# Attention phase: row maxima computed two query blocks ahead, with a two-slot q/k ring and the max rows copied by the scalar engine

A Trainium2 kernel in raw Bass, reviewed for correctness before it was run.

## The reference

~~~python
import numpy as np
import jax
import jax.numpy as jnp
def _softmax(x, axis=-1):
    return jax.nn.softmax(x, axis=axis)
def _gelu(x):
    return jax.nn.gelu(x, approximate=True)
def _silu(x):
    return jax.nn.silu(x)
def _sigmoid(x):
    return jax.nn.sigmoid(x)
def _layernorm(x, axis=-1, eps=1e-05):
    m = jnp.mean(x, axis=axis, keepdims=True)
    v = jnp.var(x, axis=axis, keepdims=True)
    return (x - m) / jnp.sqrt(v + eps)
def _scatter_add(tgt, idx, src, axis=0):
    return tgt.at[idx].add(src)
def _segment_sum(src, seg, n):
    return jax.ops.segment_sum(src, seg, n)
kernel_name = 'mk_prb_d1_jaxref_r4_5b9f2b'
def setup_inputs(seed: int=0):
    np.random.seed(seed)
    _w = jnp.asarray
    def _L0_attn_setup():
        import jax, jax.numpy as jnp
        import numpy as np
        HIDDEN = 256
        HEADS = 16
        HEAD_DIM = HIDDEN // HEADS
        SCALE = HEAD_DIM ** (-0.5)
        key = jax.random.key(seed)
        ks = jax.random.split(key, 9)
        init = 1.0 / np.sqrt(HIDDEN)
        hidden_states = jax.random.normal(ks[0], (8, 256, HIDDEN), dtype=jnp.float32)
        def lin(k):
            kw, kb = jax.random.split(k)
            W = jax.random.uniform(kw, (HIDDEN, HIDDEN), jnp.float32, -init, init)
            b = jax.random.uniform(kb, (HIDDEN,), jnp.float32, -init, init)
            return (W, b)
        Wq, bq = lin(ks[1])
        Wk, bk = lin(ks[2])
        Wv, bv = lin(ks[3])
        Wo, bo = lin(ks[4])
        return {'hidden_states': hidden_states, 'Wq': Wq, 'bq': bq, 'Wk': Wk, 'bk': bk, 'Wv': Wv, 'bv': bv, 'Wo': Wo, 'bo': bo}
    _L0_attn_in = _L0_attn_setup()
    def _L0_ffn_setup():
        import jax, jax.numpy as jnp
        import numpy as np
        import math
        GOLDEN_CENTER = 1.0 / math.e
        GOLDEN_LOWER = 0.5 - math.log(4.0 / 3.0)
        GOLDEN_UPPER = 0.5
        B, T, D = (4, 512, 256)
        E = 8
        I = 1024 // (E // 2)
        def _routing_weights(x, Wr, temperature):
            inh = jax.nn.sigmoid(x @ Wr / temperature)
            in_zone = (inh >= GOLDEN_LOWER) & (inh <= GOLDEN_UPPER)
            dist = jnp.abs(inh - GOLDEN_CENTER)
            w = jnp.exp(-dist / 0.1) * in_zone.astype(x.dtype)
            wsum = w.sum(axis=-1, keepdims=True)
            no_expert = wsum < 1e-08
            fb = jnp.exp(-dist / 0.3)
            _, top2 = jax.lax.top_k(fb, 2)
            fb_mask = jax.nn.one_hot(top2, E, dtype=x.dtype).sum(axis=-2)
            fb_w = fb * fb_mask
            fb_w = fb_w / jnp.clip(fb_w.sum(axis=-1, keepdims=True), 1e-08)
            w = jnp.where(no_expert, fb_w, w)
            wsum = w.sum(axis=-1, keepdims=True)
            return w / jnp.clip(wsum, 1e-08)
        key = jax.random.key(seed)
        k = jax.random.split(key, 6)
        s_d = 1.0 / math.sqrt(D)
        s_i = 1.0 / math.sqrt(I)
        return {'x': jax.random.normal(k[0], (B, T, D), jnp.float32), 'Wg': jax.random.normal(k[1], (E, D, I), jnp.float32) * s_d, 'Wu': jax.random.normal(k[2], (E, D, I), jnp.float32) * s_d, 'Wd': jax.random.normal(k[3], (E, I, D), jnp.float32) * s_i, 'Wr': jax.random.normal(k[4], (D, E), jnp.float32) * s_d, 'temperature': jnp.ones((1,), jnp.float32)}
    _L0_ffn_in = _L0_ffn_setup()
    _d = {'L0_attn_hidden_states': _L0_attn_in['hidden_states'], 'L0_attn_Wq': _L0_attn_in['Wq'], 'L0_attn_bq': _L0_attn_in['bq'], 'L0_attn_Wk': _L0_attn_in['Wk'], 'L0_attn_bk': _L0_attn_in['bk'], 'L0_attn_Wv': _L0_attn_in['Wv'], 'L0_attn_bv': _L0_attn_in['bv'], 'L0_attn_Wo': _L0_attn_in['Wo'], 'L0_attn_bo': _L0_attn_in['bo'], 'L0_ffn_Wg': _L0_ffn_in['Wg'], 'L0_ffn_Wu': _L0_ffn_in['Wu'], 'L0_ffn_Wd': _L0_ffn_in['Wd'], 'L0_ffn_Wr': _L0_ffn_in['Wr'], 'L0_ffn_temperature': _L0_ffn_in['temperature']}
    _x0 = _d['L0_attn_hidden_states']
    _d['L0_attn_hidden_states'] = jax.random.normal(jax.random.fold_in(jax.random.key(seed), 1), (2, 4096, 256), dtype=_x0.dtype)
    del _x0
    return _d
def reference(L0_attn_hidden_states, L0_attn_Wq, L0_attn_bq, L0_attn_Wk, L0_attn_bk, L0_attn_Wv, L0_attn_bv, L0_attn_Wo, L0_attn_bo, L0_ffn_Wg, L0_ffn_Wu, L0_ffn_Wd, L0_ffn_Wr, L0_ffn_temperature):
    def _L0_attn_ref(hidden_states, Wq, bq, Wk, bk, Wv, bv, Wo, bo):
        import jax, jax.numpy as jnp
        import numpy as np
        HIDDEN = 256
        HEADS = 16
        HEAD_DIM = HIDDEN // HEADS
        SCALE = HEAD_DIM ** (-0.5)
        b, s, d = hidden_states.shape
        q = (hidden_states @ Wq.T + bq).reshape(b, s, HEADS, HEAD_DIM)
        k = (hidden_states @ Wk.T + bk).reshape(b, s, HEADS, HEAD_DIM)
        v = (hidden_states @ Wv.T + bv).reshape(b, s, HEADS, HEAD_DIM)
        q = q * SCALE
        scores = jnp.einsum('bqhd,bkhd->bhqk', q, k)
        probs = jax.nn.softmax(scores.astype(jnp.float32), axis=-1).astype(scores.dtype)
        out = jnp.einsum('bhqk,bkhd->bqhd', probs, v).reshape(b, s, d)
        return out @ Wo.T + bo
    def _L0_ffn_ref(x, Wg, Wu, Wd, Wr, temperature):
        import jax, jax.numpy as jnp
        import numpy as np
        import math
        GOLDEN_CENTER = 1.0 / math.e
        GOLDEN_LOWER = 0.5 - math.log(4.0 / 3.0)
        GOLDEN_UPPER = 0.5
        B, T, D = (4, 512, 256)
        E = 8
        I = 1024 // (E // 2)
        def _routing_weights(x, Wr, temperature):
            inh = jax.nn.sigmoid(x @ Wr / temperature)
            in_zone = (inh >= GOLDEN_LOWER) & (inh <= GOLDEN_UPPER)
            dist = jnp.abs(inh - GOLDEN_CENTER)
            w = jnp.exp(-dist / 0.1) * in_zone.astype(x.dtype)
            wsum = w.sum(axis=-1, keepdims=True)
            no_expert = wsum < 1e-08
            fb = jnp.exp(-dist / 0.3)
            _, top2 = jax.lax.top_k(fb, 2)
            fb_mask = jax.nn.one_hot(top2, E, dtype=x.dtype).sum(axis=-2)
            fb_w = fb * fb_mask
            fb_w = fb_w / jnp.clip(fb_w.sum(axis=-1, keepdims=True), 1e-08)
            w = jnp.where(no_expert, fb_w, w)
            wsum = w.sum(axis=-1, keepdims=True)
            return w / jnp.clip(wsum, 1e-08)
        weights = _routing_weights(x, Wr, temperature)
        gate = jnp.einsum('btd,edi->beti', x, Wg)
        up = jnp.einsum('btd,edi->beti', x, Wu)
        h = jax.nn.silu(gate) * up
        e_out = jnp.einsum('beti,eid->betd', h, Wd)
        out = jnp.einsum('bte,betd->btd', weights, e_out)
        return out
    x = L0_attn_hidden_states
    xn = _layernorm(x, axis=-1)
    x = x + _L0_attn_ref(xn, L0_attn_Wq, L0_attn_bq, L0_attn_Wk, L0_attn_bk, L0_attn_Wv, L0_attn_bv, L0_attn_Wo, L0_attn_bo) + _L0_ffn_ref(xn, L0_ffn_Wg, L0_ffn_Wu, L0_ffn_Wd, L0_ffn_Wr, L0_ffn_temperature)
    return x
_drawn_inputs = setup_inputs
def setup_inputs(seed=0):
    import zlib
    import numpy as np
    out = dict(_drawn_inputs(seed))
    spreads = {}
    factors = {'L0_attn_Wq': 8.0,
     'L0_attn_bq': 8.0,
     'L0_attn_Wk': 8.0,
     'L0_attn_bk': 64.0,
     'L0_attn_Wv': 6.714,
     'L0_attn_bv': 2.761,
     'L0_attn_bo': 3.59}
    for name, (base, spread) in spreads.items():
        noise = np.random.default_rng([zlib.crc32(name.encode()), seed]).standard_normal(out[name].shape)
        drawn = base * np.exp(spread * noise) if base else spread * noise
        out[name] = jnp.asarray(drawn.astype(out[name].dtype))
    for name, factor in factors.items():
        out[name] = (out[name] * factor).astype(out[name].dtype)
    return out
~~~

## The kernel before

This version passed the check below.

Parts that the change does not touch are left out, as marked.

~~~python
import concourse.bass as bass
from concourse import mybir
from contextlib import ExitStack
F32 = mybir.dt.float32
BF16 = mybir.dt.bfloat16
F32R = mybir.dt.float32r
ALU = mybir.AluOpType
ACT = mybir.ActivationFunctionType
AX = mybir.AxisListType
P = 128
B, S, D = 2, 4096, 256
H, HD = 16, 16
E, FI = 8, 256
TOK = B * S
KC = D // P
GT = 512
NG = TOK // GT
TPG = GT // P
NT = TOK // P
HEADS = B * H
QB = S // GT
KB = S // P
QUAD = 4
QUADS = KB // QUAD
MAXW = 1024
MAXU = S // MAXW
UNITS = TPG * MAXU
PAIRS = ((0, 0), (0, 1), (1, 0), (1, 1), (0, 2), (2, 0))
ROWS = len(PAIRS) * HD
ROWSM = ROWS + 2
VC = 32
PRING = 2 * QUAD
SCALE = HD ** -0.5
EPS = 1e-5
CENTER, LOWER, UPPER = 0.36787944117144233, 0.5 - 0.28768207245178085, 0.5
TINY = 1e-8
DMA = 16
def tools(nc, ctx):
    def sb(name, shape, dt):
        return ctx.enter_context(nc.sbuf_tensor(name, shape, dt))
    def pb(name, shape, dt):
        return ctx.enter_context(nc.psum_tensor(name, shape, dt))
    def sem(name):
        return ctx.enter_context(nc.semaphore(name))
    return sb, pb, sem
def wait_alone(engine, sem, value, passed):
    engine.wait_ge(sem, value)
    engine.sem_inc(passed, 1)
def product(nc, out, lhs, rhs, low_low=False):
    terms = [(a, b) for k in range(len(lhs)) for a, b in ((0, 0), (0, 1), (1, 0)) + (((1, 1),) if low_low else ())]
    terms = [(k, a, b) for k in range(len(lhs)) for a, b in terms[:len(terms) // len(lhs)]]
# ... lines 52 to 54 left out
def setup_phase(nc, a, c):
    with ExitStack() as ctx:
# ... lines 57 to 73 left out
        experts = ("Wg", "Wu", "Wd")
        def load_experts(engine, n):
            engine.dma_start(raw[n][:, :, :, :], a[experts[n]].rearrange("e (c p) i -> p e c i", p=P)).then_inc(s_raw[n], DMA)
        @block.sync
        def _(sp):
            for n, name in enumerate(("Wq", "Wk", "Wv", "Wo")):
                sp.dma_start(wnat[:, n, :, :], a[name].rearrange("(c p) i -> p c i", p=P)).then_inc(s_w, DMA)
            sp.dma_start(bq[:, :], a["bq"].rearrange("(c p) -> p c", p=P), allow_slow_non_contiguous=True).then_inc(s_small, DMA)
            sp.dma_start(c.bk[:, :], a["bk"].rearrange("(c p) -> p c", p=P), allow_slow_non_contiguous=True).then_inc(s_small, DMA)
            sp.dma_start(c.bv[:, :], a["bv"].partition_broadcast(P)).then_inc(s_small, DMA)
            sp.dma_start(c.bo[:, :], a["bo"].partition_broadcast(P)).then_inc(s_small, DMA)
# ... lines 85 to 109 left out
        @block.scalar
        def _(act):
            for n in range(3):
                load_experts(act, n)
            for u in range(3 * KC):
                act.wait_ge(s_t, u + 1)
                nc.scalar.activation(c.wT[u // KC][0][:, u % KC, :], psT[u % 2][:, 0:D], ACT.Identity).then_inc(s_high, 1)
            for n in range(3):
                act.wait_ge(s_raw[n], DMA)
                for e0 in (0, E // 2):
                    nc.scalar.activation(c.experts[0][:, n, e0:e0 + E // 2, :, :], raw[n][:, e0:e0 + E // 2, :, :], ACT.Identity).then_inc(s_ehigh, 1)
        @block.vector
        def _(dve):
# ... lines 123 to 140 left out
            for n in range(3):
                for half, e0 in enumerate((0, E // 2)):
                    e1 = E - 2 if n == 2 and e0 else e0 + E // 2
                    dve.wait_ge(s_ehigh, 2 * n + half + 1)
                    nc.vector.tensor_tensor(c.experts[1][:, n, e0:e1, :, :], raw[n][:, e0:e1, :, :], c.experts[0][:, n, e0:e1, :, :],
                                            ALU.subtract).then_inc(s_const, 1)
MISC = (("x", 0, "dve"), ("x", 1, "dve"), ("route", 0, "dve"), ("q", 0, "act"), ("q", 1, "act"),
        ("k", 0, "act"), ("k", 1, "act"), ("v", 0, "dve"), ("v", 1, "dve"))
MISC_AFTER = {1: (0, 1), 2: (2,), 3: (3, 4), 5: (5, 6), 7: (7, 8)}
MISC_ACT = sum(m[2] == "act" for m in MISC)
MISC_DVE = len(MISC) - MISC_ACT
SPLITS = 2 * KC
LINKS = 25
def emptied(n):
    return sum(m[2] == MISC[n][2] for m in MISC[:n + 1])
def token_phase(nc, a, c):
    with ExitStack() as ctx:
        sb, pb, sem = tools(nc, ctx)
        x_in = [sb(f"x_in{i}", [P, TPG, D], F32) for i in range(2)]
        base = [sb(f"base{i}", [P, TPG, D], F32) for i in range(2)]
        xn = sb("xn", [P, TPG, D], F32)
        xT = [[sb(f"xT{i}{hl}", [P, KC, GT], F32R) for hl in range(2)] for i in range(2)]
        full = [sb(f"full{i}", [P, GT], F32) for i in range(2)]
        rest = [sb(f"rest{i}", [P, GT], F32) for i in range(2)]
        part = [sb(f"part{i}", [P, 3, GT], BF16) for i in range(2)]
        gated = [sb(f"gated{i}", [P, GT], F32) for i in range(2)]
        hraw = [sb(f"hraw{i}", [P, GT], F32) for i in range(2)]
        hid = [[sb(f"hid{i}{hl}", [P, KC, GT], F32R) for hl in range(2)] for i in range(2)]
        v_sb = [sb(f"v_sb{i}", [P, 2, D], F32) for i in range(2)]
        stats = sb("stats", [P, TPG, 6], F32)
# ... lines 171 to 177 left out
        misc = [pb(f"misc{i}", [P, 512], F32) for i in range(2)]
        gate = [pb(f"gate{i}", [P, GT], F32) for i in range(2)]
        up = [pb(f"up{i}", [P, GT], F32) for i in range(2)]
        down = [pb(f"down{i}", [P, 2, D], F32) for i in range(2)]
        x_loaded = [sem(f"x_loaded{i}") for i in range(2)]
# ... lines 183 to 205 left out
        vchain = sem("vector_chain")
        passed = sem("passed")
        block = ctx.enter_context(nc.Block())
        def rolled(engine, before, body):
            before()
            with engine.Fori(0, NG // 2 - 1) as gg:
                body(2 * gg, 0, False, True)
                body(2 * gg + 1, 1, False, True)
            body(NG - 2, 0, False, False)
            body(NG - 1, 1, True, False)
        def tokens_of(dram, g):
            return dram[bass.ds(g * GT, GT), :].rearrange("(t p) d -> p t d", p=P)
        @block.sync
        def _(sp):
            def load(g, par):
                sp.dma_start(x_in[par][:, :, :], tokens_of(a["x"], g)).then_inc(x_loaded[par], DMA)
            def store_parts(g):
                for u in range(SPLITS):
                    w, half = divmod(u, KC)
                    wait_alone(sp, parts_ready, g * SPLITS + u + 1 + 2, passed)
                    sp.dma_start(c.parts_d[w, :, half * P:(half + 1) * P, bass.ds(g * GT, GT)].rearrange("r p t -> p r t"),
                                 part[u % 2][:, :, :]).then_inc(parts_stored[u % 2], DMA)
            def store_v(g):
                for i in range(2):
                    wait_alone(sp, misc_dve, g * MISC_DVE + emptied(len(MISC) - 2 + i), passed)
                    sp.dma_start(c.v_d[bass.ds(g * GT + 2 * i * P, 2 * P), :].rearrange("(t p) d -> p t d", p=P),
                                 v_sb[i][:, :, :]).then_inc(v_stored[i], DMA)
            def before():
                for i in range(2):
                    sp.sem_inc(base_stored[i], DMA)
                    sp.sem_inc(parts_stored[i], DMA)
                    sp.sem_inc(v_stored[i], DMA)
                load(0, 0)
                load(1, 1)
                store_parts(0)
                store_v(0)
            def body(g, par, last, more):
                if more:
                    sp.wait_ge(xn_done, g + 1)
                    wait_alone(sp, base_init, g + 1, passed)
                    load(g + 2, par)
                if not last:
                    store_parts(g + 1)
                    store_v(g + 1)
                wait_alone(sp, down_used, (g + 1) * E * 2 + 2, passed)
                sp.dma_start(tokens_of(c.base_d, g), base[par][:, :, :]).then_inc(base_stored[par], DMA)
            rolled(sp, before, body)
            for i in range(2):
                sp.wait_ge(base_stored[i], (NG // 2 + 1) * DMA)
                sp.wait_ge(parts_stored[i], (SPLITS // 2 * NG + 1) * DMA)
                sp.wait_ge(v_stored[i], (NG + 1) * DMA)
        def pieces(pair, c0=0, cols=None):
            return [[v[:, k, c0:c0 + cols if cols else None] for v in pair] for k in range(KC)]
        def tile_of(pair, t):
            return pieces(pair, t * P, P)
        @block.tensor
        def _(pe):
            def misc_unit(g, par, n, first):
                kind, i, _ = MISC[n]
                if n >= 2:
                    prev = n - 2
                    pe.wait_ge(misc_act if MISC[prev][2] == "act" else misc_dve,
                               g * (MISC_ACT if MISC[prev][2] == "act" else MISC_DVE) + emptied(prev))
                elif not first:
                    pe.wait_ge(misc_dve, (g - 1) * MISC_DVE + emptied(len(MISC) - 2 + n))
# ... lines 271 to 275 left out
                elif kind == "route":
                    pe.wait_ge(misc_dve, g * MISC_DVE + KC)
                    for t in range(TPG):
                        last = product(nc, bank[:, t * E:(t + 1) * E], tile_of(xT[par], t), pieces(c.wr), low_low=True)
                elif kind in "qk":
                    last = product(nc, bank[:, :], pieces(c.wT["qk".index(kind)], i * P, P), pieces(xT[par]))
                else:
                    for j in range(2):
                        last = product(nc, bank[:, j * D:(j + 1) * D], tile_of(xT[par], 2 * i + j), pieces(c.wT[2]))
# ... lines 285 to 302 left out
            def before():
                for n in range(len(MISC)):
                    misc_unit(0, 0, n, True)
            def body(g, par, last, more):
                for e in range(E):
# ... lines 308 to 310 left out
                    if not last:
                        for n in MISC_AFTER.get(e, ()):
                            misc_unit(g + 1, 1 - par, n, False)
                down_proj(g, E - 1)
            rolled(pe, before, body)
        @block.scalar
        def _(act):
            def root(g):
                act.wait_ge(stats_done, g + 1)
                nc.scalar.activation(std[:, :], mv[:, :, 1], ACT.Sqrt, bias=c.eps[:, 0:1]).then_inc(std_done, 1)
            def misc_unit(g, par, n):
                kind, i, _ = MISC[n]
                if kind == "route":
                    act.wait_ge(misc_dve, g * MISC_DVE + emptied(n))
                    nc.scalar.activation(rt[:, 1, :, :], rt[:, 0, :, :], ACT.Exp, scale=-1.0).then_inc(exp_given, 1)
                    act.wait_ge(dist_ready, g + 1)
                    nc.scalar.activation(rt[:, 6, :, :], rt[:, 5, :, :], ACT.Exp, scale=-1.0 / 0.1).then_inc(exp_given, 1)
                    nc.scalar.activation(rt[:, 7, :, :], rt[:, 5, :, :], ACT.Exp, scale=-1.0 / 0.3).then_inc(exp_given, 1)
                    return
                if kind == "v":
                    return
                act.wait_ge(misc_full, g * len(MISC) + n + 1)
                bank = misc[(par * len(MISC) + n) % 2]
                if kind == "x":
                    nc.scalar.activation(xT[par][0][:, i, :], bank[:, :], ACT.Identity).then_inc(xh_ready, 1)
                    return
                u = (0 if kind == "q" else KC) + i
                bias, scale = (c.bqs, SCALE) if kind == "q" else (c.bk, 1.0)
                act.wait_ge(rest_ready, g * SPLITS + u + 1)
                nc.scalar.activation(full[u % 2][:, :], bank[:, :], ACT.Identity, bias=bias[:, i:i + 1], scale=scale)
                act.wait_ge(parts_stored[u % 2], (g * (SPLITS // 2) + u // 2 + 1) * DMA)
                nc.scalar.activation(part[u % 2][:, 0, :], bank[:, :], ACT.Identity, bias=bias[:, i:i + 1],
                                     scale=scale).then_inc(misc_act, 1)
            def before():
# ... lines 345 to 347 left out
            def body(g, par, last, more):
                for e in range(E):
                    for half in range(KC):
                        act.wait_ge(gu_full, (g * E + e) * KC + half + 1)
                        nc.scalar.activation(gated[half][:, :], gate[half][:, :], ACT.Silu).then_inc(silu_done, 1)
                    for half in range(KC):
                        act.wait_ge(hid_ready, (g * E + e) * KC + half + 1 + 2)
                        nc.scalar.activation(hid[e % 2][0][:, half, :], hraw[half][:, :], ACT.Identity).then_inc(hh_ready, 1)
                    if not last:
                        if e == 0:
                            root(g + 1)
                        for n in MISC_AFTER.get(e, ()):
                            misc_unit(g + 1, 1 - par, n)
            rolled(act, before, body)
        @block.gpsimd
        def _(pool):
# ... lines 364 to 369 left out
            def misc_unit(g, n):
                kind, i, _ = MISC[n]
                if kind in ("q", "k"):
                    u = (0 if kind == "q" else KC) + i
                    wait_alone(pool, rest_ready, g * SPLITS + u + 1 + 2, passed)
                    nc.gpsimd.tensor_copy(part[u % 2][:, 1, :], rest[u % 2][:, :]).then_inc(second_ready, 1)
                    pool.wait_ge(second_ready, g * SPLITS + u + 1)
# ... lines 377 to 397 left out
        def _(dve):
# ... lines 399 to 401 left out
            def norm(g, par, first):
# ... lines 403 to 405 left out
                ins.then_inc(vchain, 1)
                wait_alone(dve, vchain, g * LINKS + 1, passed)
                for t in range(TPG):
                    ins = nc.vector.bn_aggr(mv[:, t, :], stats[:, t, :])
# ... lines 410 to 465 left out
            def misc_unit(g, par, n):
# ... lines 467 to 476 left out
                elif kind in ("q", "k"):
                    u = (0 if kind == "q" else KC) + i
                    dve.wait_ge(misc_act, g * MISC_ACT + emptied(n))
                    dve.wait_ge(parts_ready, g * SPLITS + u + 1)
# ... lines 481 to 500 left out
            def before():
                dve.sem_inc(rest_ready, 2)
                dve.sem_inc(hid_ready, 2)
                dve.sem_inc(down_used, 2)
                norm(0, 0, True)
                for n in range(len(MISC)):
                    misc_unit(0, 0, n)
            def body(g, par, last, more):
                for e in range(E):
                    for half in range(KC):
                        dve.wait_ge(silu_done, (g * E + e) * KC + half + 1)
                        dve.wait_ge(hl_ready, (g * E + e) * KC + half + 1)
                        nc.vector.tensor_tensor(hraw[half][:, :], gated[half][:, :], up[half][:, :], ALU.mult).then_inc(hid_ready, 1)
                    if e:
                        add_expert(g, par, e - 1)
                    if not last:
                        if e == 0:
                            norm(g + 1, 1 - par, False)
                        for n in MISC_AFTER.get(e, ()):
                            misc_unit(g + 1, 1 - par, n)
                add_expert(g, par, E - 1)
            rolled(dve, before, body)
def attention_phase(nc, a, c):
    with ExitStack() as ctx:
        sb, pb, sem = tools(nc, ctx)
        RING = 3
        kr = sb("kr", [P, RING * S], BF16)
        qr = sb("qr", [P, RING * S], BF16)
        pr = sb("pr", [P, PRING, GT], F32)
        v_all = sb("v_all", [P, NT, D], F32)
        vst = [sb(f"vst{i}", [P, KB - QUAD, VC], F32) for i in range(2)]
        vtail = sb("vtail", [P, QUAD, VC], F32)
        oT = sb("oT", [P, GT], F32)
        mx = sb("mx", [P, TPG, MAXU], F32)
        nm = sb("nm", [P, TPG], F32)
        nmp = sb("nmp", [P, TPG, 2], BF16)
        osum = sb("osum", [P, TPG, HD + 1], F32)
        rden = sb("rden", [P, TPG], F32)
        sc = [pb(f"sc{i}", [P, MAXW], F32) for i in range(2)]
        st = [pb(f"st{i}", [P, GT], F32) for i in range(2)]
        pv = pb("pv", [P, GT], F32)
        post = pb("post", [P, GT], F32)
        loaded = [sem(f"loaded{i}") for i in range(2)]
        v_loaded = sem("v_loaded")
        v_cols = sem("v_columns_set")
        ones_set = sem("ones_set")
        sc_full = sem("sc_full")
        sc_read = sem("sc_read")
        nmp_ready = sem("nmp_ready")
        mt_full = sem("mt_full")
        m_rows = sem("m_rows")
        st_full = sem("st_full")
        exp_done = sem("exp_done")
        pv_done = sem("pv_done")
        pv_read = sem("pv_read")
        o_full = sem("o_full")
        o_read = sem("o_read")
        v_ready = sem("v_ready")
        vt_ready = sem("vt_ready")
        passed = sem("passed_a")
        max_chain, out_chain = sem("max_chain"), sem("out_chain")
        LOADS = 2 * len(PAIRS)
        block = ctx.enter_context(nc.Block())
        def rolled(engine, slot):
            slot(0, 0, 0, False, False, True)
            with engine.Fori(1, QB) as qb:
                slot(0, qb, 0, True, True, True)
            with engine.Fori(0, HEADS // 2 - 1) as i:
                with engine.Fori(0, QB) as qb:
                    slot(2 * i + 1, qb, 1, True, True, True)
                with engine.Fori(0, QB) as qb:
                    slot(2 * i + 2, qb, 0, True, True, True)
            slot(HEADS - 1, 0, 1, True, True, False)
            with engine.Fori(1, QB) as qb:
                slot(HEADS - 1, qb, 1, True, False, False)
        def ring(stage):
            return (stage % RING) * S
        @block.sync
        def _(sp):
            def load(n, par):
                h, tok = n % H, (n // H) * S
                for w, dst in ((0, qr), (1, kr)):
                    for i, pair in enumerate(PAIRS):
                        sp.dma_start(dst[i * HD:(i + 1) * HD, bass.ds(ring(n), S)],
                                     c.parts_d[w, pair[w], bass.ds(h * HD, HD), bass.ds(tok, S)]).then_inc(loaded[par], DMA)
            def reload(n, par):
                wait_alone(sp, st_full, (n - RING + 1) * QB * KB, passed)
                load(n, par)
            load(0, 0)
            sp.dma_start(v_all[:, :, :], c.v_d.rearrange("(t p) d -> p t d", p=P)).then_inc(v_loaded, DMA)
            load(1, 1)
            sp.wait_ge(loaded[0], LOADS * DMA)
            load(2, 0)
            with sp.Fori(0, (HEADS - RING - 1) // 2) as i:
                reload(2 * i + RING, 1)
                reload(2 * i + RING + 1, 0)
            reload(HEADS - 1, 1)
        @block.gpsimd
        def _(pool):
            def v_of(n, k0, k1):
                return v_all[:, bass.ds((n // H) * KB + k0, k1 - k0), bass.ds((n % H) * HD, HD)]
            def tail(n):
                nc.gpsimd.tensor_copy(vtail[:, :, 0:HD], v_of(n, KB - QUAD, KB)).then_inc(vt_ready, 1)
            def main(n, par):
                nc.gpsimd.tensor_copy(vst[par][:, :, 0:HD], v_of(n, 0, KB - QUAD)).then_inc(v_ready, 1)
            for v in (vst[0], vst[1], vtail):
                nc.gpsimd.memset(v[:, :, HD:HD + 1], 1.0).then_inc(v_cols, 1)
                nc.gpsimd.memset(v[:, :, HD + 1:VC], 0.0).then_inc(v_cols, 1)
            pool.wait_ge(v_loaded, DMA)
            main(0, 0)
            tail(0)
            main(1, 1)
            def stage(n, par):
                wait_alone(pool, pv_done, n * QB * QUADS + 2, passed)
                tail(n)
                main(n + 1, 1 - par)
            with pool.Fori(0, HEADS // 2 - 1) as i:
                stage(2 * i + 1, 1)
                stage(2 * i + 2, 0)
            pool.wait_ge(pv_done, (HEADS - 1) * QB * QUADS + 2)
            tail(HEADS - 1)
        @block.tensor
        def _(pe):
            def max_unit(stage, qb, u):
                t, k = divmod(u, MAXU)
                n = (stage * QB + qb) * UNITS + u
                pe.wait_ge(sc_read, n + 1)
                for j in range(MAXW // GT):
                    last = nc.tensor.matmul(sc[u % 2][:, j * GT:(j + 1) * GT],
                                            qr[0:ROWS, bass.ds(ring(stage) + qb * GT + t * P, P)],
                                            kr[0:ROWS, bass.ds(ring(stage) + k * MAXW + j * GT, GT)], start=True, stop=True)
                last.then_inc(sc_full, 1)
            def max_rows(n):
                pe.wait_ge(nmp_ready, n + 1)
                for t in range(TPG):
                    last = nc.tensor.matmul(post[ROWS:ROWSM, t * P:(t + 1) * P], nmp[:, t, :], c.identb[:, :], start=True, stop=True)
                last.then_inc(mt_full, 1)
            def scores(stage, qb, kb):
                n = (stage * QB + qb) * KB + kb
                pe.wait_ge(exp_done, n + 1)
                nc.tensor.matmul(st[kb % 2][:, :], kr[0:ROWSM, bass.ds(ring(stage) + kb * P, P)],
                                 qr[0:ROWSM, bass.ds(ring(stage) + qb * GT, GT)], start=True, stop=True).then_inc(st_full, 1)
            def times_v(quad, v, exps):
                pe.wait_ge(exp_done, exps + 2)
                for j in range(QUAD):
                    last = nc.tensor.matmul(pv[VC * j:VC * (j + 1), :], v[:, j, :], pr[:, (quad % 2) * QUAD + j, :],
                                            start=(quad == 0), stop=(quad == QUADS - 1))
                last.then_inc(pv_done, 1)
            def out_back(s):
                pe.wait_ge(pv_read, s + 1)
                for t in range(TPG):
                    last = nc.tensor.transpose(post[:, t * P:(t + 1) * P], oT[:, t * P:(t + 1) * P], c.ident[:, :])
                last.then_inc(o_full, 1)
            pe.sem_inc(pv_done, 2)
            pe.wait_ge(v_cols, 6)
            pe.wait_ge(ones_set, 1)
            pe.wait_ge(loaded[0], LOADS * DMA)
            with pe.Fori(0, QB) as qb:
                for u in range(UNITS):
                    max_unit(0, qb, u)
                max_rows(qb)
            def slot(stage, qb, par, pending_out, pending_max, maxima):
                s = stage * QB + qb
                pe.wait_ge(m_rows, s + 1)
                if maxima:
                    pe.wait_ge(loaded[1 - par], ((stage + 1) // 2 + 1) * LOADS * DMA)
                for quad in range(QUADS):
                    scores(stage, qb, 4 * quad)
                    scores(stage, qb, 4 * quad + 1)
                    if maxima:
                        max_unit(stage + 1, qb, 2 * quad)
                        max_unit(stage + 1, qb, 2 * quad + 1)
                    scores(stage, qb, 4 * quad + 2)
                    scores(stage, qb, 4 * quad + 3)
                    if quad == 0 and pending_out:
                        pe.wait_ge(vt_ready, (s - 1) // QB + 1)
                        times_v(QUADS - 1, vtail, s * KB)
                    if quad == 1:
                        pe.wait_ge(v_ready, stage + 1)
                        if pending_out:
                            pe.wait_ge(pv_read, s)
                    if quad:
                        times_v(quad - 1, vst[par][:, (quad - 1) * QUAD:quad * QUAD, :], s * KB + quad * QUAD)
                    if quad == 2 and pending_out:
                        if pending_max:
                            pe.wait_ge(m_rows, s + QB - 1)
                        else:
                            pe.wait_ge(m_rows, HEADS * QB)
                            pe.wait_ge(o_read, s - 1)
                        out_back(s - 1)
                    if quad == 4 and pending_max:
                        pe.wait_ge(o_read, s)
                        max_rows(s + QB - 1)
            rolled(pe, slot)
            pe.wait_ge(vt_ready, HEADS)
            times_v(QUADS - 1, vtail, HEADS * QB * KB)
            pe.wait_ge(o_read, HEADS * QB - 1)
            out_back(HEADS * QB - 1)
        @block.scalar
        def _(act):
            act.sem_inc(exp_done, 2)
            def sums_read(s):
                act.wait_ge(pv_done, (s + 1) * QUADS + 2)
                nc.scalar.activation(oT[:, :], pv[:, :], ACT.Identity).then_inc(pv_read, 1)
            def slot(stage, qb, par, pending_out, pending_max, maxima):
                s = stage * QB + qb
                for kb in range(KB):
                    if kb % QUAD == 0:
                        act.wait_ge(pv_done, s * QUADS + kb // QUAD + 1)
                    act.wait_ge(st_full, s * KB + kb + 1)
                    nc.scalar.activation(pr[:, kb % PRING, :], st[kb % 2][:, :], ACT.Exp).then_inc(exp_done, 1)
                    if kb == QUAD and pending_out:
                        sums_read(s - 1)
            rolled(act, slot)
            sums_read(HEADS * QB - 1)
        @block.vector
        def _(dve):
            dve.sem_inc(sc_read, 2)
            dve.sem_inc(out_chain, 1)
            nc.vector.memset(kr[ROWS:ROWSM, :], 1.0).then_inc(ones_set, 1)
            def step(instruction, s, value):
                instruction.then_inc(s, 1)
                dve.wait_ge(s, value)
            def max_unit(n, u):
                dve.wait_ge(sc_full, n * UNITS + u + 1)
                nc.vector.reduce_max(mx[:, u // MAXU, u % MAXU:u % MAXU + 1], sc[u % 2][:, :], AX.X).then_inc(sc_read, 1)
            def maxima_done(n):
                dve.wait_ge(sc_read, (n + 1) * UNITS + 2)
                step(nc.vector.tensor_reduce(nm[:, :], mx[:, :, :], AX.X, ALU.max, negate=True), max_chain, 2 * n + 1)
                step(nc.vector.tensor_copy(nmp[:, :, 0], nm[:, :]), max_chain, 2 * n + 2)
                nc.vector.tensor_tensor(nmp[:, :, 1], nm[:, :], nmp[:, :, 0], ALU.subtract).then_inc(nmp_ready, 1)
            def rows_kept(n):
                dve.wait_ge(mt_full, n + 1)
                nc.vector.tensor_copy(qr[ROWS:ROWSM, bass.ds(ring(n // QB) + (n % QB) * GT, GT)],
                                      post[ROWS:ROWSM, :]).then_inc(m_rows, 1)
            def output_kept(s):
                stage, qb = s // QB, s % QB
                dve.wait_ge(out_chain, 2 * s + 1)
                dve.wait_ge(o_full, s + 1)
                o = post[:, :].rearrange("p (t j v) -> p t v j", t=TPG, v=VC)[:, :, 0:HD + 1, :]
                step(nc.vector.tensor_reduce(osum[:, :, :], o, AX.X, ALU.add), o_read, s + 1)
                step(nc.vector.reciprocal(rden[:, :], osum[:, :, HD]), out_chain, 2 * s + 2)
                nc.vector.tensor_tensor(c.attn[:, bass.ds((stage // H) * KB + qb * TPG, TPG), bass.ds((stage % H) * HD, HD)],
                                        osum[:, :, 0:HD], rden[:, :].unsqueeze(2).broadcast_to([P, TPG, HD]),
                                        ALU.mult).then_inc(out_chain, 1)
            with dve.Fori(0, QB) as qb:
                for u in range(UNITS):
                    max_unit(qb, u)
                maxima_done(qb)
                rows_kept(qb)
            def slot(stage, qb, par, pending_out, pending_max, maxima):
                s = stage * QB + qb
                for quad in range(QUADS):
                    if maxima:
                        max_unit(s + QB, 2 * quad)
                        max_unit(s + QB, 2 * quad + 1)
                    if quad == 2 and pending_out:
                        output_kept(s - 1)
                    if quad == 4 and pending_max:
                        rows_kept(s + QB - 1)
                if maxima:
                    maxima_done(s + QB)
            rolled(dve, slot)
            output_kept(HEADS * QB - 1)
def output_phase(nc, a, c):
    with ExitStack() as ctx:
        sb, pb, sem = tools(nc, ctx)
        base = [sb(f"o_base{i}", [P, TPG, D], F32) for i in range(2)]
        att = [sb(f"att{i}", [P, TPG, D], F32) for i in range(2)]
        attT = [sb(f"attT{i}", [P, KC, GT], F32) for i in range(2)]
        tp = [[pb(f"tp{i}{k}", [P, GT], F32) for k in range(KC)] for i in range(2)]
        ob = [[pb(f"ob{i}{k}", [P, 2, D], F32) for k in range(2)] for i in range(2)]
        passed = sem("passed_o")
        base_in = [sem(f"base_in{i}") for i in range(2)]
        stored = [sem(f"stored{i}") for i in range(2)]
        att_ready = sem("att_ready")
        tp_full = sem("tp_full")
        attT_ready = sem("attT_ready")
        ob_full = sem("ob_full")
        sum_ready = sem("sum_ready")
        block = ctx.enter_context(nc.Block())
        def tokens_of(dram, g):
            return dram[bass.ds(g * GT, GT), :].rearrange("(t p) d -> p t d", p=P)
        def rolled(engine, body):
            with engine.Fori(0, NG // 2 - 1) as gg:
                body(2 * gg, 0, True)
                body(2 * gg + 1, 1, True)
            body(NG - 2, 0, True)
            body(NG - 1, 1, False)
        @block.sync
        def _(sp):
            def load(g, par):
                wait_alone(sp, stored[par], (g // 2 + 1) * DMA, passed)
                sp.dma_start(base[par][:, :, :], tokens_of(c.base_d, g)).then_inc(base_in[par], DMA)
            def body(g, par, more):
                if more:
                    load(g + 1, 1 - par)
                wait_alone(sp, sum_ready, g + 1 + 2, passed)
                sp.dma_start(tokens_of(a["out"], g), base[par][:, :, :]).then_inc(stored[par], DMA)
            sp.sem_inc(stored[0], DMA)
            sp.sem_inc(stored[1], DMA)
            load(0, 0)
            rolled(sp, body)
            for i in range(2):
                sp.wait_ge(stored[i], (NG // 2 + 1) * DMA)
        @block.gpsimd
        def _(pool):
            def body(g, par, more):
                wait_alone(pool, attT_ready, g * KC + 2, passed)
                nc.gpsimd.tensor_copy(att[par][:, :, :], c.attn[:, bass.ds(g * TPG, TPG), :]).then_inc(att_ready, 1)
            rolled(pool, body)
        @block.tensor
# ... lines 813 to 832 left out
        @block.scalar
        def _(act):
            def body(g, par, more):
                for k in range(KC):
                    act.wait_ge(tp_full, g * KC + k + 1)
                    if k == 0:
                        act.wait_ge(sum_ready, g + 1)
                    nc.scalar.activation(attT[par][:, k, :], tp[par][k][:, :], ACT.Identity).then_inc(attT_ready, 1)
            act.sem_inc(attT_ready, 4)
            rolled(act, body)
        @block.vector
        def _(dve):
# ... lines 845 to 854 left out
def layer(nc, x, Wq, bq, Wk, bk, Wv, bv, Wo, bo, Wg, Wu, Wd, Wr, temperature, out):
# ... lines 856 to 858 left out
    c.parts_d = nc.dram_tensor("parts_d", (2, 3, D, TOK), BF16, kind="Internal").ap()
    c.base_d = nc.dram_tensor("base_d", (TOK, D), F32, kind="Internal").ap()
    c.v_d = nc.dram_tensor("v_d", (TOK, D), F32, kind="Internal").ap()
    with ExitStack() as ctx:
# ... lines 863 to 865 left out
        c.woT = sb("woT", [P, KC, D], F32)
        with ExitStack() as early_ctx:
            sb, _, _ = tools(nc, early_ctx)
            c.experts = [sb(f"experts{hl}", [P, 3, E, KC, FI], F32R) for hl in range(2)]
# ... lines 870 to 877 left out
        c.attn = ctx.enter_context(nc.sbuf_tensor("attn", [P, NT, D], F32))
        attention_phase(nc, a, c)
        output_phase(nc, a, c)
_INS = ["L0_attn_hidden_states", "L0_attn_Wq", "L0_attn_bq", "L0_attn_Wk", "L0_attn_bk", "L0_attn_Wv", "L0_attn_bv", "L0_attn_Wo",
        "L0_attn_bo", "L0_ffn_Wg", "L0_ffn_Wu", "L0_ffn_Wd", "L0_ffn_Wr", "L0_ffn_temperature"]
def kernel(**inputs):
    import numpy as _np
    import concourse.bacc as _bacc
    from concourse.bass_utils import run_bass_kernel_spmd as _run
    nc = _bacc.Bacc("TRN2", target_bir_lowering=False, num_devices=1)
    arrays, args = {}, []
    for name in _INS:
        arr = _np.ascontiguousarray(inputs[name])
        arrays[f"in_{name}"] = arr
        args.append(nc.dram_tensor(f"in_{name}", arr.shape, mybir.dt.from_np(arr.dtype), kind="ExternalInput").ap())
    args.append(nc.dram_tensor("out_0", (B, S, D), F32, kind="ExternalOutput").ap())
# ... lines 894 to 896 left out
~~~

## The change

The row maxima used to run a whole head ahead of the scores, which needed three q/k slots in SBUF. They now run `LEAD = 2` query blocks ahead, so `RING` drops to 2 and one `loaded` semaphore paces the loads one head at a time. The copy of the transposed maxima into `qr[ROWS:ROWSM]` moves from the vector engine to the scalar engine. This relieves the vector queue.

~~~diff
--- before.py
+++ after.py
@@ -522,9 +522,9 @@
             rolled(dve, before, body)
 def attention_phase(nc, a, c):
     with ExitStack() as ctx:
         sb, pb, sem = tools(nc, ctx)
-        RING = 3
+        RING = 2
         kr = sb("kr", [P, RING * S], BF16)
         qr = sb("qr", [P, RING * S], BF16)
         pr = sb("pr", [P, PRING, GT], F32)
         v_all = sb("v_all", [P, NT, D], F32)
@@ -539,9 +539,9 @@
         sc = [pb(f"sc{i}", [P, MAXW], F32) for i in range(2)]
         st = [pb(f"st{i}", [P, GT], F32) for i in range(2)]
         pv = pb("pv", [P, GT], F32)
         post = pb("post", [P, GT], F32)
-        loaded = [sem(f"loaded{i}") for i in range(2)]
+        loaded = sem("loaded")
         v_loaded = sem("v_loaded")
         v_cols = sem("v_columns_set")
         ones_set = sem("ones_set")
         sc_full = sem("sc_full")
@@ -559,43 +559,41 @@
         vt_ready = sem("vt_ready")
         passed = sem("passed_a")
         max_chain, out_chain = sem("max_chain"), sem("out_chain")
         LOADS = 2 * len(PAIRS)
+        LEAD = 2
         block = ctx.enter_context(nc.Block())
         def rolled(engine, slot):
-            slot(0, 0, 0, False, False, True)
+            slot(0, 0, 0, False, True, True)
             with engine.Fori(1, QB) as qb:
                 slot(0, qb, 0, True, True, True)
             with engine.Fori(0, HEADS // 2 - 1) as i:
                 with engine.Fori(0, QB) as qb:
                     slot(2 * i + 1, qb, 1, True, True, True)
                 with engine.Fori(0, QB) as qb:
                     slot(2 * i + 2, qb, 0, True, True, True)
-            slot(HEADS - 1, 0, 1, True, True, False)
-            with engine.Fori(1, QB) as qb:
-                slot(HEADS - 1, qb, 1, True, False, False)
+            with engine.Fori(0, QB - LEAD) as qb:
+                slot(HEADS - 1, qb, 1, True, True, True)
+            slot(HEADS - 1, QB - 2, 1, True, True, False)
+            slot(HEADS - 1, QB - 1, 1, True, False, False)
         def ring(stage):
             return (stage % RING) * S
         @block.sync
         def _(sp):
-            def load(n, par):
+            def load(n):
                 h, tok = n % H, (n // H) * S
                 for w, dst in ((0, qr), (1, kr)):
                     for i, pair in enumerate(PAIRS):
                         sp.dma_start(dst[i * HD:(i + 1) * HD, bass.ds(ring(n), S)],
-                                     c.parts_d[w, pair[w], bass.ds(h * HD, HD), bass.ds(tok, S)]).then_inc(loaded[par], DMA)
-            def reload(n, par):
+                                     c.parts_d[w, pair[w], bass.ds(h * HD, HD), bass.ds(tok, S)]).then_inc(loaded, DMA)
+            load(0)
+            sp.dma_start(v_all[:, :, :], c.v_d.rearrange("(t p) d -> p t d", p=P)).then_inc(v_loaded, DMA)
+            sp.wait_ge(loaded, LOADS * DMA)
+            load(1)
+            with sp.Fori(RING, HEADS) as n:
+                wait_alone(sp, loaded, n * LOADS * DMA, passed)
                 wait_alone(sp, st_full, (n - RING + 1) * QB * KB, passed)
-                load(n, par)
-            load(0, 0)
-            sp.dma_start(v_all[:, :, :], c.v_d.rearrange("(t p) d -> p t d", p=P)).then_inc(v_loaded, DMA)
-            load(1, 1)
-            sp.wait_ge(loaded[0], LOADS * DMA)
-            load(2, 0)
-            with sp.Fori(0, (HEADS - RING - 1) // 2) as i:
-                reload(2 * i + RING, 1)
-                reload(2 * i + RING + 1, 0)
-            reload(HEADS - 1, 1)
+                load(n)
         @block.gpsimd
         def _(pool):
             def v_of(n, k0, k1):
                 return v_all[:, bass.ds((n // H) * KB + k0, k1 - k0), bass.ds((n % H) * HD, HD)]
@@ -620,12 +618,12 @@
             pool.wait_ge(pv_done, (HEADS - 1) * QB * QUADS + 2)
             tail(HEADS - 1)
         @block.tensor
         def _(pe):
-            def max_unit(stage, qb, u):
+            def max_unit(n, u):
                 t, k = divmod(u, MAXU)
-                n = (stage * QB + qb) * UNITS + u
-                pe.wait_ge(sc_read, n + 1)
+                stage, qb = n // QB, n % QB
+                pe.wait_ge(sc_read, n * UNITS + u + 1)
                 for j in range(MAXW // GT):
                     last = nc.tensor.matmul(sc[u % 2][:, j * GT:(j + 1) * GT],
                                             qr[0:ROWS, bass.ds(ring(stage) + qb * GT + t * P, P)],
                                             kr[0:ROWS, bass.ds(ring(stage) + k * MAXW + j * GT, GT)], start=True, stop=True)
@@ -653,24 +651,24 @@
                 last.then_inc(o_full, 1)
             pe.sem_inc(pv_done, 2)
             pe.wait_ge(v_cols, 6)
             pe.wait_ge(ones_set, 1)
-            pe.wait_ge(loaded[0], LOADS * DMA)
-            with pe.Fori(0, QB) as qb:
+            pe.wait_ge(loaded, LOADS * DMA)
+            for n in range(LEAD):
                 for u in range(UNITS):
-                    max_unit(0, qb, u)
-                max_rows(qb)
+                    max_unit(n, u)
+            max_rows(0)
             def slot(stage, qb, par, pending_out, pending_max, maxima):
                 s = stage * QB + qb
                 pe.wait_ge(m_rows, s + 1)
                 if maxima:
-                    pe.wait_ge(loaded[1 - par], ((stage + 1) // 2 + 1) * LOADS * DMA)
+                    pe.wait_ge(loaded, ((s + LEAD) // QB + 1) * LOADS * DMA)
                 for quad in range(QUADS):
                     scores(stage, qb, 4 * quad)
                     scores(stage, qb, 4 * quad + 1)
                     if maxima:
-                        max_unit(stage + 1, qb, 2 * quad)
-                        max_unit(stage + 1, qb, 2 * quad + 1)
+                        max_unit(s + LEAD, 2 * quad)
+                        max_unit(s + LEAD, 2 * quad + 1)
                     scores(stage, qb, 4 * quad + 2)
                     scores(stage, qb, 4 * quad + 3)
                     if quad == 0 and pending_out:
                         pe.wait_ge(vt_ready, (s - 1) // QB + 1)
@@ -681,17 +679,13 @@
                             pe.wait_ge(pv_read, s)
                     if quad:
                         times_v(quad - 1, vst[par][:, (quad - 1) * QUAD:quad * QUAD, :], s * KB + quad * QUAD)
                     if quad == 2 and pending_out:
-                        if pending_max:
-                            pe.wait_ge(m_rows, s + QB - 1)
-                        else:
-                            pe.wait_ge(m_rows, HEADS * QB)
-                            pe.wait_ge(o_read, s - 1)
                         out_back(s - 1)
                     if quad == 4 and pending_max:
-                        pe.wait_ge(o_read, s)
-                        max_rows(s + QB - 1)
+                        if pending_out:
+                            pe.wait_ge(o_read, s)
+                        max_rows(s + 1)
             rolled(pe, slot)
             pe.wait_ge(vt_ready, HEADS)
             times_v(QUADS - 1, vtail, HEADS * QB * KB)
             pe.wait_ge(o_read, HEADS * QB - 1)
@@ -701,17 +695,24 @@
             act.sem_inc(exp_done, 2)
             def sums_read(s):
                 act.wait_ge(pv_done, (s + 1) * QUADS + 2)
                 nc.scalar.activation(oT[:, :], pv[:, :], ACT.Identity).then_inc(pv_read, 1)
+            def rows_kept(n):
+                act.wait_ge(mt_full, n + 1)
+                nc.scalar.activation(qr[ROWS:ROWSM, bass.ds(ring(n // QB) + (n % QB) * GT, GT)],
+                                     post[ROWS:ROWSM, :], ACT.Identity).then_inc(m_rows, 1)
+            rows_kept(0)
             def slot(stage, qb, par, pending_out, pending_max, maxima):
                 s = stage * QB + qb
                 for kb in range(KB):
                     if kb % QUAD == 0:
                         act.wait_ge(pv_done, s * QUADS + kb // QUAD + 1)
                     act.wait_ge(st_full, s * KB + kb + 1)
                     nc.scalar.activation(pr[:, kb % PRING, :], st[kb % 2][:, :], ACT.Exp).then_inc(exp_done, 1)
-                    if kb == QUAD and pending_out:
+                    if kb == QUAD - 1 and pending_out:
                         sums_read(s - 1)
+                    if kb == 6 * QUAD - 1 and pending_max:
+                        rows_kept(s + 1)
             rolled(act, slot)
             sums_read(HEADS * QB - 1)
         @block.vector
         def _(dve):
@@ -728,12 +729,8 @@
                 dve.wait_ge(sc_read, (n + 1) * UNITS + 2)
                 step(nc.vector.tensor_reduce(nm[:, :], mx[:, :, :], AX.X, ALU.max, negate=True), max_chain, 2 * n + 1)
                 step(nc.vector.tensor_copy(nmp[:, :, 0], nm[:, :]), max_chain, 2 * n + 2)
                 nc.vector.tensor_tensor(nmp[:, :, 1], nm[:, :], nmp[:, :, 0], ALU.subtract).then_inc(nmp_ready, 1)
-            def rows_kept(n):
-                dve.wait_ge(mt_full, n + 1)
-                nc.vector.tensor_copy(qr[ROWS:ROWSM, bass.ds(ring(n // QB) + (n % QB) * GT, GT)],
-                                      post[ROWS:ROWSM, :]).then_inc(m_rows, 1)
             def output_kept(s):
                 stage, qb = s // QB, s % QB
                 dve.wait_ge(out_chain, 2 * s + 1)
                 dve.wait_ge(o_full, s + 1)
@@ -742,25 +739,22 @@
                 step(nc.vector.reciprocal(rden[:, :], osum[:, :, HD]), out_chain, 2 * s + 2)
                 nc.vector.tensor_tensor(c.attn[:, bass.ds((stage // H) * KB + qb * TPG, TPG), bass.ds((stage % H) * HD, HD)],
                                         osum[:, :, 0:HD], rden[:, :].unsqueeze(2).broadcast_to([P, TPG, HD]),
                                         ALU.mult).then_inc(out_chain, 1)
-            with dve.Fori(0, QB) as qb:
-                for u in range(UNITS):
-                    max_unit(qb, u)
-                maxima_done(qb)
-                rows_kept(qb)
+            def maxima_of(n, units):
+                for u in units:
+                    max_unit(n, u)
+                if units[-1] == UNITS - 1:
+                    maxima_done(n)
+            for n in range(LEAD):
+                maxima_of(n, range(UNITS))
             def slot(stage, qb, par, pending_out, pending_max, maxima):
                 s = stage * QB + qb
                 for quad in range(QUADS):
                     if maxima:
-                        max_unit(s + QB, 2 * quad)
-                        max_unit(s + QB, 2 * quad + 1)
+                        maxima_of(s + LEAD, (2 * quad, 2 * quad + 1))
                     if quad == 2 and pending_out:
                         output_kept(s - 1)
-                    if quad == 4 and pending_max:
-                        rows_kept(s + QB - 1)
-                if maxima:
-                    maxima_done(s + QB)
             rolled(dve, slot)
             output_kept(HEADS * QB - 1)
 def output_phase(nc, a, c):
     with ExitStack() as ctx:
~~~

## The check

The check is the build for the chip, then a run in the instruction-level simulator with its race detector on. The run must end, and the outputs must be finite and agree with the reference within bounds. The ways it can end:

A. it passes
B. a data race: two accesses to the same memory (SBUF, PSUM or DRAM) that nothing orders, a PSUM bank conflict among them
C. a semaphore race: a wait that different increments can meet, or an increment or clear that is not ordered with a wait and can change what the wait sees
D. deadlock or hang: instructions wait on each other for ever, whether the build finds the cycle, the simulator stops, or the run times out
E. NaN or inf turns up in an output or on the way
F. wrong values: finite, but they differ from the reference by more than the check allows
G. a read of memory that was never written or still holds another tile's data, or an access out of bounds
H. the build refuses the kernel: no space, an operand or instruction that the hardware rules do not allow, or a check of the builder such as low-precision accumulation
I. the chip stops the program with an error

## The review, before the run

Constants: QB = 8, KB = 32, UNITS = 16, QUADS = 8, HEADS = 32, so 256 slots.

**q/k ring.** `load(n)` overwrites the slot of head n-2 after `st_full >= (n-1)*256`, which means every score of head n-2 has finished. The maxima of head n-2 end at slot 8(n-2)+5, earlier in PE order. They are also covered through `m_rows`. Safe.

**`loaded`.** Each load adds 12*16 = 192. SP waits for `n * LOADS * DMA` before issuing load n, so no two loads overlap and each threshold has one meaning. PE needs head stage+1 from slot 8*stage+6. That load waits only for the scores of head stage-1, so there is no cycle.

**`post` bank.**
- `out_back(s-1)` follows `pe.wait_ge(m_rows, s + 1)`, so ACT has already read rows s.
- `max_rows(s+1)` follows `o_read >= s`, so DVE has already read output s-1.
- The final `out_back(255)` waits for `o_read >= 255`.
- ACT and DVE never read the bank unordered. Safe.

**`qr` max rows.** ACT writes block s+1 after many `st_full` waits of slot s, long after the scores that used that position two heads earlier. PE reads them after `m_rows`. The values are already bf16, so the Identity copy is exact.

**Waits inside a slot.**
- `sums_read(s-1)` after kb = 3 needs `pv_done >= 8s+2`. The tail product in quad 0 supplies it and needs `exp_done >= 32s+2`.
- `rows_kept(s+1)` after kb = 23 needs quad 4's `max_rows`. Scores 24 and 25 need exps only up to kb = 23.
- `max_unit` 8 needs the reduce after `output_kept`, which needs quad 2's `out_back`.
- No cycle found.

**Loop ends.** Slots 0 to 253 produce maxima 2 to 255. Slot 254 transposes rows 255, and slot 255 transposes none. The counts match.

**`sc`.** `sc_read` starts at 2, and PE waits for `n*UNITS+u+1`. The banks alternate correctly across blocks.

**`nmp`, steady state.** There is one buffer. PE reads block s+1 in quad 4 of slot s. DVE rewrites it in `maxima_done(s+2)` only after `sc_full` from quad 7 of the same slot. That increment is later in PE order, and the Trainium skill's TensorE page says matmuls complete in program order. Safe.

**`nmp`, prologue: least trusted.** PE now issues all 32 max units for n = 0 and n = 1 and only then `max_rows(0)`. DVE runs `for n in range(LEAD): maxima_of(n, range(UNITS))`, so it executes `maxima_done(0)`, sixteen reduces, then `maxima_done(1)`.

The second call writes `nmp[:, :, 0]` and `nmp[:, :, 1]`, the same bytes that `max_rows(0)` reads. Before those writes DVE waits for:
- `sc_full >= 32`, met by max unit 31, which precedes `max_rows(0)` on PE;
- `sc_read >= 34`, its own reduces;
- `max_chain`, its own steps.

None of these implies that `max_rows(0)` has run. On the reading side, `pe.wait_ge(nmp_ready, 1)` gives only a lower bound and does not stop block 1 from replacing block 0.

The old prologue closed this gap. DVE called `rows_kept(qb)`, which waits on `mt_full`, before starting the next block. Moving `rows_kept` to ACT removed that edge, and only the steady-state loop regained an equivalent one.

By timing PE probably wins: after unit 31 DVE still has a 1024-column reduce and a small reduce to do, while PE has only four short matmuls. The values would then be right, but an ordering-based detector still sees an unordered read and write. A remedy is to place `max_rows(0)` before block 1's max units on PE, so that `sc_full` orders it, or to double-buffer `nmp`.

**Build.** Nested `//` and `%` on loop values were used before. The activation starts at partition 96. PSUM still takes eight banks and SBUF use shrinks.

Chances: A 8%, B 84%, C 2%, D 2%, E 0.5%, F 1.5%, G 0.5%, H 1%, I 0.5%.

Forecast: B

## The result

The version failed with a data race.

~~~text
RaceCondition: Single-core race (core 0)
WRITE(nmp) without proper synchronization with prior op READ(nmp) which is PE instruction #7633, but this WRITE is only synchronized with PE instructions through #7632.
Prior Instruction I-5356 :  PE Matmult wait:S[nmp_ready]>=1 out=[dt.float32@post_set+49152:[[512, 2], [1, 128]]] in=[dt.bfloat16@identb_set:[[128, 128], [1, 128]], dt.bfloat16@nmp_set:[[8, 128], [1, 2]]] start_tensor_calc=True stop_tensor_calc=True tile_size=(128, 32) tile_position=(0, 96) 
Current Instruction I-8314 : DVE TensorCopy wait:S[max_chain]>=3 out=[dt.bfloat16@nmp_set:[[8, 128], [2, 4]]] in=[dt.float32@nm_set:[[4, 128], [1, 4]]]  update:S[max_chain]++1
~~~

## The repair

A later version passed the same check. Against the failing version:

~~~diff
--- before.py
+++ after.py
@@ -722,18 +722,20 @@
             def step(instruction, s, value):
                 instruction.then_inc(s, 1)
                 dve.wait_ge(s, value)
             def max_unit(n, u):
                 dve.wait_ge(sc_full, n * UNITS + u + 1)
                 nc.vector.reduce_max(mx[:, u // MAXU, u % MAXU:u % MAXU + 1], sc[u % 2][:, :], AX.X).then_inc(sc_read, 1)
             def maxima_done(n):
                 dve.wait_ge(sc_read, (n + 1) * UNITS + 2)
                 step(nc.vector.tensor_reduce(nm[:, :], mx[:, :, :], AX.X, ALU.max, negate=True), max_chain, 2 * n + 1)
+                if not isinstance(n, int) or n:
+                    dve.wait_ge(mt_full, n)
                 step(nc.vector.tensor_copy(nmp[:, :, 0], nm[:, :]), max_chain, 2 * n + 2)
                 nc.vector.tensor_tensor(nmp[:, :, 1], nm[:, :], nmp[:, :, 0], ALU.subtract).then_inc(nmp_ready, 1)
             def output_kept(s):
                 stage, qb = s // QB, s % QB
                 dve.wait_ge(out_chain, 2 * s + 1)
                 dve.wait_ge(o_full, s + 1)
                 o = post[:, :].rearrange("p (t j v) -> p t v j", t=TPG, v=VC)[:, :, 0:HD + 1, :]
                 step(nc.vector.tensor_reduce(osum[:, :, :], o, AX.X, ALU.add), o_read, s + 1)
                 step(nc.vector.reciprocal(rden[:, :], osum[:, :, HD]), out_chain, 2 * s + 2)
~~~

## Why

The buffer is `nmp`, and there is only one: `nmp = sb("nmp", [P, TPG, 2], BF16)`. DVE writes it in `maxima_done(n)`, and PE reads it in `max_rows(n)`. Reuse is safe only if DVE's write for block n is ordered after PE's read for block n-1.

**Before the change**, DVE provided that order itself. In the prologue it called `rows_kept(qb)`, which begins with `dve.wait_ge(mt_full, n + 1)`, before it started the next block. `mt_full` is raised by the last matmul of `max_rows`. The change moved `rows_kept` to the scalar engine, and the wait went with it, so DVE no longer waits on `mt_full` anywhere.

**Where this leaves a hole.** On PE the new prologue runs `for n in range(LEAD):` over all units of blocks 0 and 1, and only then `max_rows(0)`. On DVE, `for n in range(LEAD): maxima_of(n, range(UNITS))` runs straight from block 0 into `maxima_done(1)`. Before writing `nmp` again, DVE has waited for three things:
- `sc_full` up to 1*16+15+1 = 32, which PE raises with its last max unit, just before `max_rows(0)`;
- `sc_read >= 34`, raised by DVE's own reduces after the initial 2;
- `max_chain >= 3`, raised by its own `tensor_reduce`.

None of these covers `max_rows(0)`. PE's wait on `nmp_ready` holds the read back until block 0 is written, but nothing holds DVE back from block 1.

**The message fits.** The write waits for `max_chain` at least 3, which is `2 * n + 1` with n = 1. Its output steps by 2, as `nmp[:, :, 0]` does. The read waits for `nmp_ready` at least 1, which is `n + 1` with n = 0. Its output offset 49152 is 96*512, the first column of `post[ROWS:ROWSM, ...]`, so it is the first matmul of `max_rows(0)`. DVE being synchronised through #7632, one short of #7633, agrees with `sc_full` from the preceding max unit being its latest knowledge of PE.

**In the slots** the order survives. Slot s issues `max_rows(s + 1)` in quad 4 and the last max units of block s+2 in quad 7. DVE's wait for those units therefore covers the earlier read.

**The repair** adds `dve.wait_ge(mt_full, n)` before the `tensor_copy` into `nmp[:, :, 0]`. `mt_full >= n` means `max_rows(n-1)` has finished. The later write to `nmp[:, :, 1]` is covered too, because it follows in DVE's order. This is a cure: it adds the missing edge from reader to writer.

The condition `if not isinstance(n, int) or n:` only skips n = 0, where there is no earlier reader. No cycle arises. `max_rows(0)` needs `nmp_ready` from `maxima_done(0)`. In a slot, what `max_rows(s + 1)` and the PE instructions before it need from DVE all precedes the new wait in DVE's order: reduces of block s+2 up to unit 7, `o_read` from `output_kept(s - 1)`, which DVE runs in quad 2, and `nmp_ready` from an earlier block.

By the code, the wait is needed only for n = 1 and redundant in the slots. No run of a form limited to the prologue is shown. The ring of two, the single `loaded` semaphore, the loop ends and the copy on the scalar engine are unchanged in the version that passed. For this race, what mattered was the removal of DVE's `mt_full` wait together with the two-block prologue.

The message lists PE's read as the prior instruction and DVE's write as the current one, so it does not show PE taking block 1's bytes; it reports the missing order.

## On a chip

The Trainium overview page says the engines run in parallel and that unsynchronised access to the same memory is a real hazard, so a late PE could take block 1's negated maxima for block 0's queries. By the code the shift is the same for all keys of a query and divides out in `osum[:, :, 0:HD]` times `rden`, so harm would come mainly through overflow or underflow in `ACT.Exp`. PE has only four short matmuls to issue while DVE still has two reductions, so the order would probably come out right, but nothing shown measures this.

## The review in hindsight

The review chose B and named the buffer, the two sides and the trip that the tool then reported. The deciding step was to list each wait that DVE passes before the second `nmp` write and ask which PE instruction each one proves finished. It found that `sc_full >= 32` comes from a max unit "which precedes `max_rows(0)` on PE", so it proves too little.

Two further steps made this firm. It treated the prologue separately from the slots, where the last max units come after `max_rows` and the same wait does suffice. It also compared with the old prologue and saw that moving `rows_kept` took DVE's wait on `mt_full` away.

Its remark that PE probably wins by timing did not weaken the forecast, since the detector asks for order. Both of its remedies, moving `max_rows(0)` ahead of block 1's units or double-buffering `nmp`, are sound by the code, but no run of either is shown; the repair instead put the `mt_full` wait back on DVE.

## What to carry to other kernels

When an instruction moves to another engine, list the waits that leave with it and ask which later writes on the old engine relied on them. A wait for "data ready" protects the reader's first look at a buffer, not the buffer against its next write; a single buffer needs an edge back from the reader. Check prologues apart from the steady loop, because a different issue order can leave the same semaphore one instruction short of the read.
